# A change to a kernel

A Trainium2 kernel in raw Bass for eight cores. Each change is traced through the code before it is run; then its result is given, and at the end why.

## The inputs

From the reference program:

~~~python
kernel_name = 'mk_macaron_d2_jaxref_r8_9ea596'
~~~

The reference program's inputs, by name, type and shape, before any split over the cores:

~~~text
L0_attn_x: float32 [32, 256, 128]
L0_attn_w_qkv: float32 [384, 128]
L0_attn_w_proj: float32 [128, 128]
L0_attn_b_proj: float32 [128]
L0_ffn_W_r: float32 [128, 128]
L0_ffn_W_k: float32 [128, 128]
L0_ffn_W_v: float32 [128, 128]
L0_ffn_mu_r: float32 [128]
L0_ffn_mu_k: float32 [128]
L1_attn_W_qkv: float32 [128, 3072]
L1_attn_b_qkv: float32 [3072]
L1_attn_W_out: float32 [1024, 128]
L1_attn_b_out: float32 [128]
L1_ffn_weight: float32 [128, 128]
L1_ffn_alpha: float32 [1]
L1_ffn_bias: float32 [128]
~~~

## The kernel

This version passes the check below. Parts that the changes do not touch are left out, as marked.

~~~python
from contextlib import ExitStack
import numpy as np
import concourse.bass as bass
import concourse.mybir as mybir
from concourse.bass_utils import run_bass_kernel_spmd
F32 = mybir.dt.float32
F32R = mybir.dt.float32r
ALU = mybir.AluOpType
ACT = mybir.ActivationFunctionType
AX_X = mybir.AxisListType.X
CORES = 8
BATCH, S, C = 32, 256, 128
NB = BATCH // CORES
P = 128
J = S // P
H, D = 16, 64
HD = H * D
PAIRS = H // 2
# ... lines 19 to 31 left out
NEVER = 1e6
DVE_PIECES = (0, 1, 4, 5)
NORM, UPDATE = "dve", "dve"
WARM_GAP, WARM_SHARE = 0.3, 0.6
# ... lines 36 to 41 stand in the diff
    if value > 0:
        eng.wait_ge(sem, value)
class Pair:
    def __init__(self, n):
        self.n = n
        self.b, self.pr = divmod(n, PAIRS)
        self.slot = n % 2
        self.at = n % SLOTS
# ... lines 50 to 54 left out
def macaron_kernel(nc, x_in, w_qkv0, w_proj0, b_proj0, W_r, W_k, W_v, mu_r, mu_k,
                   W_qkv1, b_qkv1, W_out1, b_out1, w_tern, alpha, bias_tern, pos_t, x_out):
    ctx = ExitStack()
    with ctx:
        def sb(name, shape, dt=F32):
            return ctx.enter_context(nc.sbuf_tensor(name, shape, dt))
        def sem(name):
            return ctx.enter_context(nc.semaphore(name))
        def sems(prefix, names):
            return {n: sem(f"{prefix}_{n}") for n in names.split()}
        x = sb("x", [P, NB, J, C])
        ident, ones = sb("ident", [P, P]), sb("ones", [P, P])
        stats = sb("stats", [P, NB, J, 6])
        moments = sb("moments", [P, NB, J, 2])
        var_eps, rstd = sb("var_eps", [P, NB, J]), sb("rstd", [P, NB, J])
        minus_half = sb("minus_half", [P, J])
        w_raw = sb("w_raw", [P, 8, P])
        FR, FK, FV, WQ, WK, WV, WP, TW = range(8)
        wT = sb("wT", [P, 8, P])
        wr_prev, wk_prev = sb("wr_prev", [P, P]), sb("wk_prev", [P, P])
        w_A = sb("w_A", [P, P])
        mu_rows = sb("mu_rows", [2, P])
        mu = sb("mu", [P, 4])
        bqkv_rows = sb("bqkv_rows", [3 * PAIRS, P])
# ... lines 79 to 85 stand in the diff
        work = sb("work", [P, NB, WORK])
        def tile(at, count):
            return work[:, :, at * S:(at + count) * S]
# ... lines 89 to 107 left out
        o_odd, odd_sum = sb("o_odd", [P, 2, J, C]), sb("odd_sum", [P, 2, J, C])
        w1_raw = sb("w1_raw", [P, 3 * HD])
        p1 = w1_raw[:, 0:4 * J * S].rearrange("p (s h c q) -> p s h c q", s=2, h=2, c=J)
        def bank(name, width=1):
            return ctx.enter_context(nc.psum_tensor(name, [P, 512 * width], F32))
        bank0, bank12, bank3, bank45, bank6, bank7 = (
            bank(name, width) for name, width in (("bank0", 1), ("bank12", 2), ("bank3", 1), ("bank45", 2),
                                                  ("bank6", 1), ("bank7", 1)))
        banks = [bank0, bank12[:, 0:512], bank12[:, 512:1024], bank3, bank45[:, 0:512], bank45[:, 512:1024],
                 bank6, bank7]
        def halves(b, w=C):
            return banks[b][:, 0:J * w].rearrange("p (j c) -> p j c", j=J)
        def two(ap):
            return ap.rearrange("p (j c) -> p j c", j=J)
# ... lines 122 to 130 left out
        x_flat = x[:, :, :, :].rearrange("p b j c -> p b (j c)")
        N_CONSTS = 4
        MU_BANK, FR_BANK, FKV_BANK, ATTN0_BANK, TERN_BANK, BQKV_BANK = 2, 6, 3, 3, 3, 3
# ... lines 134 to 172 left out
        def setup_pe(pe):
# ... lines 174 to 176 left out
            pe.transpose(banks[MU_BANK][:, 0:2], mu_rows[:, :], ident[0:2, 0:2]).then_inc(u["mu_ready"], 1)
            pe.transpose(banks[FR_BANK][:, 0:P], w_raw[:, FR, :], ident[:, :]).then_inc(u["ffn_wT_ready"], 1)
            for i, k in enumerate((FK, FV)):
                mm = pe.transpose(banks[FKV_BANK][:, i * P:(i + 1) * P], w_raw[:, k, :], ident[:, :])
            mm.then_inc(u["ffn_wT_ready"], 1)
        def setup_dve(dve):
            dve.wait_ge(u["mu_ready"], 1)
            dve.tensor_copy(mu[:, 0:2], banks[MU_BANK][:, 0:2]).then_inc(u["mu_ready"], 1)
            dve.tensor_scalar(mu[:, 2:4], banks[MU_BANK][:, 0:2], -1.0, 1.0, ALU.mult, ALU.add).then_inc(u["mu_ready"], 1)
            dve.wait_ge(u["mu_ready"], 3)
            dve.wait_ge(u["ffn_wT_ready"], 1)
            for out, share in ((wT[:, FR, :], mu[:, 0:1]), (wr_prev[:, :], mu[:, 2:3])):
                dve.tensor_scalar(out, banks[FR_BANK][:, 0:P], share, None, ALU.mult).then_inc(u["ffn_w_ready"], 1)
        def setup_act(act):
            act.wait_ge(u["mu_ready"], 3)
            act.wait_ge(u["ffn_wT_ready"], 2)
            for out, share in ((wT[:, FK, :], mu[:, 1:2]), (wk_prev[:, :], mu[:, 3:4])):
                act.activation(out, banks[FKV_BANK][:, 0:P], ACT.Copy, scale=share).then_inc(u["ffn_w_ready"], 1)
            act.activation(wT[:, FV, :], banks[FKV_BANK][:, P:2 * P], ACT.Copy, scale=0.25).then_inc(u["ffn_w_ready"], 1)
        N_FFN_W = 5
        def attn0_w_pe(pe):
            pe.wait_ge(u["attn0_w_loaded"], 16 * 2)
            pe.wait_ge(u["ffn_w_ready"], N_FFN_W)
            pe.matmul(banks[ATTN0_BANK][:, 0:P], w_raw[:, WQ, :], w_raw[:, WK, :], start=True, stop=True)
# ... lines 201 to 210 stand in the diff
        def attn0_w_act(act):
            at = banks[ATTN0_BANK]
            act.wait_ge(u["attn0_wT_ready"], 1)
            act.activation(w_A[:, :], at[:, 0:P], ACT.Copy, scale=ATTN0_SCALE).then_inc(u["attn0_w_ready"], 1)
            act.copy(wT[:, WV:WP + 1, :].rearrange("p k c -> p (k c)"), at[:, P:3 * P]).then_inc(u["attn0_w_ready"], 1)
        def tern_abs_dve(dve):
            dve.wait_ge(u["tern_w_loaded"], 16 * 2)
            dve.tensor_reduce(tern[:, 0:1], w_raw[:, TW, :], AX_X, ALU.add,
                              apply_absolute_value=True).then_inc(u["tern_abs"], 1)
        def tern_w_dve(dve):
            at = banks[TERN_BANK]
            count = [0]
            def chained(ins):
                count[0] += 1
# ... lines 225 to 238 stand in the diff
        PIECE = 512
        PIECES = 2 * HD // PIECE
        def w1_piece(i):
# ... lines 242 to 255 left out
        VO_BANK, HALF_PAIRS = 3, PAIRS // 2
        def vo_heads(i):
            half, par = divmod(i, 2)
            return slice(half * PAIRS + par, (half + 1) * PAIRS, 2)
        def vo_turn_pe(half):
            def run(pe):
# ... lines 262 to 266 left out
                for i in range(HALF_PAIRS):
                    at = 2 * HD + (half * HALF_PAIRS + i) * P
                    mm = pe.transpose(banks[VO_BANK][:, i * P:(i + 1) * P], w1_raw[:, at:at + P], ident[:, :])
# ... lines 270 to 310 left out
        def bqkv_act(act):
            act.wait_ge(u["bqkv_T_ready"], 1)
            act.copy(bqkv[:, :, :].rearrange("p z i -> p (z i)"),
                     banks[BQKV_BANK][:, 0:3 * PAIRS]).then_inc(u["bqk_ready"], 1)
        def bv_rows_pe(pe):
            pe.wait_ge(u["bqk_ready"], 1)
            for i in range(PAIRS):
                mm = pe.matmul(banks[BQKV_BANK][:, P:2 * P], bqkv[:, 2, i:i + 1].to_broadcast([P, P]), wout[:, i, :],
                               start=(i == 0), stop=(i == PAIRS - 1))
            mm.then_inc(u["bv_rows_ready"], 1)
        def bout_dve(dve):
            dve.wait_ge(u["bias_loaded"], 16 * 3)
            dve.wait_ge(u["bv_rows_ready"], 1)
            dve.tensor_tensor(bout_b[:, :], bout_b[:, :], banks[BQKV_BANK][:, P:2 * P],
                              ALU.add).then_inc(u["bout_ready"], 1)
        LN = "stats moments var_ready rstd xn_ready t_ready"
        LN_PLAN = (("dve", "stats", 0.57), ("dve", "moments", 0.34), ("pool", "deviation", 1.05),
                   (NORM, "normalise", 1.6 if NORM == "pool" else 0.72), ("pe", "turn", 0.22))
        BIAS_PLAN = (("pool", "bias", 0.74, SIDE),)
        def ln_stats(dve, q, s):
            for j in range(J):
                dve.bn_stats(stats[:, s, j, :], x[:, s, j, :]).then_inc(q["stats"], 1)
        def ln_moments(dve, q, s):
            for j in range(J):
                dve.wait_ge(q["stats"], J * s + j + 1)
                dve.bn_aggr(moments[:, s, j, :], stats[:, s, j, :]).then_inc(q["moments"], 1)
        def ln_deviation(pool, q, s):
            pool.wait_ge(q["moments"], J * (s + 1))
            pool.tensor_scalar(var_eps[:, s, :], moments[:, s, :, 1], EPS, None, ALU.add).then_inc(q["var_ready"], 1)
            pool.wait_ge(q["var_ready"], s + 1)
            pool.tensor_tensor(rstd[:, s, :], var_eps[:, s, :], minus_half[:, :], ALU.pow).then_inc(q["rstd"], 1)
        def ln_normalise(dve, q, s):
            dve.wait_ge(q["rstd"], s + 1)
            for j in range(J):
# ... lines 345 to 351 stand in the diff
            for j in range(J):
                pe.wait_ge(q["xn_ready"], J * s + j + 1)
                mm = pe.transpose(out[:, j, :], xn[:, s, j, :], ident[:, :])
            mm.then_inc(q["t_ready"], 1)
        CHAIN_BANKS = ([(0, 1)] * 5, [(4, 6)] * 5, [(7, 7)] * 5, [(5, 5)] * AWAY + [(7, 7)] * (5 - AWAY))
        def bank_a(s, at):
            return banks[CHAIN_BANKS[s][at][0]][:, 0:S]
        def bank_b(s, at):
            return banks[CHAIN_BANKS[s][at][1]][:, S:2 * S]
# ... lines 361 to 444 left out
        def attn0_layer(at, q, before):
# ... lines 446 to 450 left out
            def pe(eng, step, s):
                A, B = CHAIN_BANKS[s][at]
# ... lines 453 to 494 left out
            def act(eng, step, s):
                A, B = CHAIN_BANKS[s][at]
# ... lines 497 to 507 left out
                elif step == "exp":
                    eng.wait_ge(q["max_ready"], s + 1)
                    for j in range(J):
                        eng.activation(prob[:, s, j * S:(j + 1) * S], halves(B, S)[:, j, :], ACT.Exp,
                                       bias=nmax0[:, s, j:j + 1],
                                       accum_out=den0[:, s, j:j + 1]).then_inc(q["exp_ready"], 1)
                elif step == "turned probs":
                    eng.wait_ge(q["pT_ready"], s + 1)
                    eng.copy(probT[:, s, :], banks[A][:, :]).then_inc(q["pT_copied"], 1)
                elif step == "divide":
                    eng.wait_ge(q["den_ready"], s + 1)
                    eng.wait_ge(q["o_ready"], s + 1)
                    for j in range(J):
                        eng.activation(two(orow[:, s, :])[:, j], two(bank_b(s, at))[:, j], ACT.Copy,
                                       scale=rden0[:, s, j:j + 1]).then_inc(q["o_copied"], 1)
            def dve(eng, step, s):
                if step == "stats":
                    eng.wait_ge(before["updated"], s + 1)
# ... lines 526 to 537 left out
                elif step == "update":
                    eng.wait_ge(q["y_ready"], s + 1)
                    eng.wait_ge(q["bias_added"], s + 1)
                    eng.tensor_tensor(x_flat[:, s, :], x_flat[:, s, :], bank_b(s, at), ALU.add).then_inc(q["updated"], 1)
            def pool(eng, step, s):
                if step == "deviation":
                    ln_deviation(eng, q, s)
                elif step == "normalise":
                    ln_normalise(eng, q, s)
# ... lines 547 to 560 stand in the diff
                    eng.wait_ge(q["xT_ready"], s + 1)
                    for j in range(J):
                        mm = eng.matmul(two(bank_b(s, at))[:, j, :], xT[:, s, 1 + j * P:1 + (j + 1) * P], wT[:, TW, :],
                                        start=True, stop=True)
                    mm.then_inc(q["y_ready"], 1)
            def act(eng, step, s):
                eng.wait_ge(q["t_ready"], s + 1)
                eng.copy(xT[:, s, 1:1 + S], bank_a(s, at)).then_inc(q["xT_ready"], 1)
            def dve(eng, step, s):
                if step == "stats":
                    eng.wait_ge(before["updated"], s + 1)
# ... lines 572 to 591 stand in the diff
            PLAN = LN_PLAN + (("act", "high", 0.38), ("dve", "low", 0.48))
            def pe(eng, step, s):
                enter_banks(eng, s, at)
                turn_tokens(eng, q, s, two(bank_a(s, at)))
            def act(eng, step, s):
                eng.wait_ge(q["t_ready"], s + 1)
# ... lines 598 to 604 stand in the diff
                elif step == "normalise":
                    ln_normalise(eng, q, s)
                elif step == "low":
                    eng.wait_ge(q["x_hi_ready"], s + 1)
                    eng.tensor_tensor(x_lo[:, s, :], bank_a(s, at), x_hi[:, s, :].bitcast(F32),
# ... lines 610 to 618 left out
        a_b = sems("ab", LN + " bias_added xT_ready xA_ready v_ready xA_copied v_copied s_ready "
                              "max_ready exp_ready pT_ready pT_copied den_ready o_ready o_copied y_ready updated")
        t_d = sems("td", LN + " bias_added xT_ready y_ready updated")
        s_e = sems("se", LN + " x_hi_ready x_lo_ready")
        t_f = sems("tf", LN + " bias_added xT_ready y_ready updated")
        layer_sems = (f_a, a_b, f_c, t_d, s_e)
        layers = (ffn_layer(0, f_a, None), attn0_layer(1, a_b, f_a), ffn_layer(2, f_c, a_b), tern_layer(3, t_d, f_c),
# ... lines 626 to 632 stand in the diff
        def apart(t):
            return t.n >= APART_FROM
        def o_bank(t, par):
            return 7 if par and apart(t) else 6
# ... lines 637 to 648 stand in the diff
        def misc_use(t, place):
            for pr, at, what, part, back in MISC_USES:
                if (pr, at) == (t.pr, place) and in_misc(what, t.b - back):
                    return what, part, t.b - back
            return None
        def misc_before(t, place):
            at = [use[:2] for use in MISC_USES].index((t.pr, place)) + len(MISC_USES) * t.b
            for before in range(at - 1, -1, -1):
                b, k = divmod(before, len(MISC_USES))
                _, _, what, part, back = MISC_USES[k]
# ... lines 659 to 674 stand in the diff
        def has_part(engine, name, t):
            if name in ("misc 0", "misc 1"):
                use = misc_use(t, int(name[-1]))
# ... lines 678 to 689 stand in the diff
                return t.exists and not on_dve(t, 1)
            return t.exists
# ... lines 692 to 698 stand in the diff
                return MISC_US[misc_use(t, int(name[-1]))[0]]
            return PART_US["act", "misc"] if engine == "act" else PART_US["dve", "tern"]
        def done(engine, name, n):
            return part_end.get((engine, name, n), NEVER) + HOPS[engine] if n >= 0 else 0.0
        def odd_done(n):
            return done(*(("dve", "odd") if n >= 0 and on_dve(Pair(n), 1) else ("act", "divide odd")), n)
        def misc_done(engine, use):
            return misc_end.get((engine, *use), NEVER) + HOPS[engine]
        def misc_freed(t, place):
            before = misc_before(t, place)
# ... lines 709 to 740 stand in the diff
            if name == "project":
                return max(loaded, done("dve", "sums", n - 1), done("dve", "rest of queries", n - 1),
                           ended.get((SPLITS, PIECES - 1), NEVER) + HOPS["dve"])
            if name == "sums":
                return max(done("act", "split queries", n), done("pool", "rest of keys", n - 2),
# ... lines 746 to 770 left out
            if name == "weigh even":
                free_at = done("dve", "even", n - 1) if n > APART_FROM else odd_done(n - 1)
                return max(done("act", "exp", n), free_at, ended.get((VO, VO_GROUPS), NEVER),
                           misc_done("act", ("values", J * (t.pr // PG) + J - 1, b)))
            if name == "weigh odd":
                free_at = odd_done(n - 1) if apart(t) else done("dve", "even", n)
                if n == APART_FROM:
                    free_at = max(free_at, *(ended.get((s, END), NEVER) + HOPS["dve"] for s in range(NB)))
# ... lines 779 to 784 stand in the diff
                b_2, pr_2 = divmod(n - b - 2, PAIRS - 1)
                return max(done("dve", "odd", n), done("pool", "add odd", b_2 * PAIRS + pr_2))
            return done("act", "divide odd", n)
        ATTN0_W, TERN_W, SPLITS, BIASES, ZEROS, VO = range(NB, NB + 6)
        PARTS = [("pe", "maxima", "turn maxima"), ("pe", "weigh even", "weigh odd"),
                 ("pe", "misc 0", "misc 1"), ("pe", "scores"), ("pe", "project"),
# ... lines 791 to 797 stand in the diff
        CHAINS = LOOP + len(PARTS)
        chain_plan = [[(at, *planned) for at, layer in enumerate(layers) for planned in layer["plan"][s]] for s in range(NB)]
# ... lines 800 to 806 stand in the diff
            ("dve", w1_lo(i), 0.75, SIDE) if i in DVE_PIECES else ("pool", w1_lo(i), 1.3, SIDE))])
        chain_plan.append([(0, *planned) for planned in (
            ("pe", bqkv_pe, 0.1), ("act", bqkv_act, 0.2), ("pe", bv_rows_pe, 1.8), ("dve", bout_dve, 0.3))])
# ... lines 810 to 813 left out
                ("pe", vo_pe(i), 1.2), ("act", vo_hi_act(i), 0.59), ("dve", vo_lo_dve(i), 0.72))])
        for engine, *names in PARTS:
            chain_plan.append([(n, engine, name, part_us(engine, name, Pair(n))) for n in range(LAST_STEP + 1)
# ... lines 817 to 823 stand in the diff
        place, last = [0] * CHAINS, [None] * CHAINS
        ready = [*STARTS, *LOADED] + [0.0] * len(PARTS)
        ended, part_end, misc_end, pe_us = {}, {}, {}, []
        def passed(s, layer, step):
            return (layer, step) not in {planned[::2][:2] for planned in chain_plan[s][place[s]:]}
        def could_begin(s):
# ... lines 830 to 836 left out
            if (s, layer, step) == (0, 0, "keys"):
                begin = max(begin, FIRST_WEIGHTS)
            for chain, at in after.get((s, layer, step), ()):
                begin = max(begin, ended.get((chain, at), NEVER) + HOPS["dve"])
# ... lines 841 to 847 stand in the diff
            return s >= LOOP and chain_plan[s][place[s]][1:3] in (("pe", "maxima"), ("pe", "scores"))
        def order(s):
            layer, engine, step = chain_plan[s][place[s]][:3]
# ... lines 851 to 880 left out
        at, seen = 0.0, False
        for k, (begin, s, layer, step) in enumerate(chain_steps["pe"]):
# ... lines 883 to 900 left out
                    step(eng)
        def o_head(t, par):
            return banks[o_bank(t, par)][:, 0:J * VW].rearrange("p (j w) -> p j w", j=J)
        def wait_o_read(eng, t, par):
            if par == 0 or t.pr == PAIRS - 1:
                wait(eng, q["x_added"], added(t.n - 1) + J * (par + 1) if t.n >= 0 else 0)
            else:
                wait(eng, q["odd_divided"], J * (t.n - t.b) + J if t.n >= 0 else 0)
        def attn1_pe(eng):
            def project(t):
                if t.pr == 0:
# ... lines 912 to 914 left out
                wait(eng, q["k_sum_ready"], t.n)
                wait(eng, q["q_lo_ready"], t.n)
                cols = slice(t.pr * P, (t.pr + 1) * P)
                for z in range(2):
# ... lines 919 to 921 left out
                    mm = eng.matmul(out, wqk_lo[:, z, cols], x_hi[:, t.b, :], start=False, stop=True)
                mm.then_inc(q["qk_ready"], 1)
            def row_max(t):
# ... lines 925 to 929 left out
                wait(eng, q["mT_copied"], t.n)
                for j in range(J):
                    for par, r in enumerate(HALF):
                        mm = eng.matmul(halves(MAX_BANK[par], S)[:, j, :], q_hi[r, t.at, j * P:(j + 1) * P],
                                        k_hi[r, t.at, :], start=True, stop=True)
                        if j == J - 1:
                            mm.then_inc(q["max_scored"], 1)
            def turn_maxima(t):
                eng.wait_ge(q["max_ready"], t.n + 1)
                eng.transpose(banks[MAX_BANK[0]][0:2 * J, 0:P], nm1[:, t.slot, :], ident[:, :]).then_inc(q["mT_ready"], 1)
            def scores(t):
                if t.n == 0:
                    eng.wait_ge(s_e["x_lo_ready"], 2)
                    eng.wait_ge(layer_sems[AWAY - 1]["updated"], NB)
# ... lines 944 to 948 left out
                for c in range(J):
# ... lines 950 to 952 left out
                    for i, (k_part, q_part) in enumerate(terms):
                        for par, r in enumerate(HALF):
                            mm = eng.matmul(halves(S_BANK[par], S)[:, c, :], k_part[r], q_part[r], start=(i == 0),
                                            stop=(i == len(terms) - 1))
                            if c == J - 1 and i == len(terms) - 1:
                                mm.then_inc(q["scores_ready"], 1)
            def weigh(t, par):
# ... lines 960 to 963 left out
                if par == 0 and t.pr % PG == 0:
                    eng.wait_ge(q["v_copied"], t.b * VG + J * (t.pr // PG + 1))
                if apart(t):
                    if t.n == APART_FROM and par == 1:
                        eng.wait_ge(s_e["x_lo_ready"], NB)
                    wait_o_read(eng, t.back(1), par if t.n > APART_FROM else 1)
# ... lines 970 to 973 left out
                for j in range(J):
                    for c in range(J):
                        mm = eng.matmul(o_head(t, par)[:, j, :], p1[:, t.slot, par, c, j * P:(j + 1) * P],
                                        v1[:, c, 2 * t.pr + par, :], start=(c == 0), stop=(c == J - 1))
                mm.then_inc(q["pv_ready"], 1)
            def misc(t, place):
                what, part, b = misc_use(t, place)
                before = misc_before(t, place)
# ... lines 982 to 984 left out
                else:
                    last, last_part, last_b = before
                    if last == "values":
                        eng.wait_ge(q["v_copied"], last_b * VG + last_part + 1)
# ... lines 989 to 995 stand in the diff
                    g, j = divmod(part, J)
                    heads = slice(g * HG, (g + 1) * HG)
                    toks = slice(j * P, (j + 1) * P)
                    out = banks[MISC][:, :]
# ... lines 1000 to 1002 left out
                    eng.matmul(out, lo, wvo_hi[:, heads, :].rearrange("p h c -> p (h c)"), start=False, stop=True).then_inc(q["v_ready"], 1)
                elif what == "tern turn":
# ... lines 1005 to 1011 stand in the diff
                        mm = eng.matmul(halves(MISC)[:, j, :], xT[:, b, 1 + j * P:1 + (j + 1) * P], wT[:, TW, :],
                                        start=True, stop=True)
                    mm.then_inc(t_f["y_ready"], 1)
            def part(name, t):
                if name == "maxima":
# ... lines 1017 to 1030 left out
        def attn1_act(eng):
            def exp(t):
                eng.wait_ge(q["scores_ready"], 2 * (t.n + 1))
                wait(eng, q["pv_ready"], 2 * (t.n - 1))
                eng.activation(p1[:, t.slot, :, :, :].rearrange("p h c q -> p (h c q)"), bank45[:, :], ACT.Exp,
                               scale=ATTN1_SCALE).then_inc(q["exp_ready"], 1)
            def misc(t, place):
                what, part, b = misc_use(t, place)
                if what == "values":
                    g, j = divmod(part, J)
                    eng.wait_ge(q["v_ready"], b * VG + part + 1)
# ... lines 1042 to 1044 left out
                else:
                    eng.wait_ge(t_f["t_ready"], b + 1)
                    eng.copy(xT[:, b, 1:1 + S], banks[MISC][:, 0:S]).then_inc(t_f["xT_ready"], 1)
            def divide_odd(t):
                eng.wait_ge(q["rden_ready"], 2 * (t.n + 1))
                k = t.n - t.b
                wait(eng, q["odd_added"], k - 1)
                for j in range(J):
                    eng.activation(o_odd[:, k % 2, j, :], o_head(t, 1)[:, j, 0:C], ACT.Copy,
                                   scale=rden1[:, t.slot, 1, j:j + 1]).then_inc(q["odd_divided"], 1)
            def part(name, t):
                if name == "turned maxima":
                    eng.wait_ge(q["mT_ready"], t.n + 1)
                    wait(eng, m_placed[t.slot], 32 * (t.n // 2))
                    eng.copy(m_rows[:, t.slot, :], banks[MAX_BANK[0]][0:2 * J, 0:P]).then_inc(q["mT_copied"], 1)
# ... lines 1060 to 1065 left out
                elif name == "split keys":
                    eng.wait_ge(q["k_sum_ready"], t.n + 1)
                    wait(eng, q["scores_ready"], 2 * (t.n - SLOTS + 1))
                    eng.copy(k_hi[:, t.at, :], k_sum[:, t.slot, :]).then_inc(q["k_hi_ready"], 1)
                elif name == "split queries":
# ... lines 1071 to 1073 left out
                    wait(eng, q["scores_ready"], 2 * (t.n - SLOTS + 1))
                    eng.activation(q_hi[:, t.at, :], halves(QK_BANK, S)[:, 0, :], ACT.Identity,
                                   bias=bqk[:, 0, t.pr:t.pr + 1]).then_inc(q["q_hi_ready"], 1)
# ... lines 1077 to 1082 stand in the diff
                eng.reciprocal(rden1[:, t.slot, par, :], o_head(t, par)[:, :, C]).then_inc(q["rden_ready"], 1)
# ... lines 1084 to 1110 stand in the diff
                elif name == "rest of queries":
                    eng.wait_ge(q["q_hi_ready"], t.n + 1)
                    eng.scalar_tensor_tensor(out=q_lo[:, t.at, :], in0=halves(QK_BANK, S)[:, 0, :],
# ... lines 1114 to 1120 stand in the diff
                    eng.wait_ge(q["q_hi_ready"], t.n + 1)
                    wait(eng, q["k_lo_ready"], t.n - 1)
                    wait(eng, q["k_hi_ready"], t.n - 1)
                    eng.scalar_tensor_tensor(out=k_sum[:, t.slot, :], in0=halves(QK_BANK, S)[:, 1, :],
                                             scalar=bqk[:, 1, t.pr:t.pr + 1], in1=pos[:, :], op0=ALU.add,
                                             op1=ALU.add).then_inc(q["k_sum_ready"], 1)
                elif name in ("even", "odd"):
# ... lines 1128 to 1135 stand in the diff
            wait(eng, q["scores_ready"], 2 * (t.n - SLOTS + 1))
            eng.tensor_tensor(k_lo[:, t.at, :], k_sum[:, t.slot, :], k_hi[:, t.at, :].bitcast(F32),
                              ALU.subtract).then_inc(q["k_lo_ready"], 1)
        def attn1_pool(eng):
            def part(name, t):
# ... lines 1141 to 1144 left out
                    rest_of_keys(eng, t)
                elif name == "add odd":
                    k = t.n - t.b
# ... lines 1148 to 1154 stand in the diff
                                      odd_sum[:, t.b % 2] if t.pr else bout_b[:, :].unsqueeze(1).to_broadcast([P, J, C]),
                                      ALU.add).then_inc(q["odd_added"], 1)
                elif name == "deviation":
# ... lines 1158 to 1165 stand in the diff
                if name == "place maxima":
                    eng.wait_ge(q["mT_copied"], t.n + 1)
                    wait(eng, q["scores_ready"], 2 * (t.n - 1))
                    if t.n == 0:
                        eng.wait_ge(u["max_at_ready"], 3)
                    for par, row in enumerate((0, D)):
                        eng.dma_start(max_row[row:row + 1, t.slot, :].bitcast(F32).rearrange("o (j p) -> o j p", j=J),
# ... lines 1173 to 1180 stand in the diff
        @block.sync
        def _(sp):
            setup_sync(sp)
            run_chains(sp, "sp", attn1_sync(sp))
            sp.wait_ge(stored, 16 * NB)
# ... lines 1186 to 1226 left out
~~~

## The check

Each version is built for the chip and then run in the instruction-level simulator with its race detector on. The run must end, and the outputs must be finite and agree with the reference within bounds. A version can fail by a data race, a semaphore race, a deadlock, NaN or inf, wrong values, a read of memory that it has not written, or a refusal by the build. The simulator fills memory that was never written with NaN and refuses most reads of bytes that still belong to an earlier tile. The race detector takes semaphore waits and drains, with what follows from them, as order. Queue order serves between TensorE's matmuls and transposes, except in the row-tile case below; on another engine it does not order a compute instruction's write after an earlier compute instruction's read, whatever the distance. It also counts as data races, when nothing orders them, two engines on one PSUM bank and 32-partition quadrant, reads included; two matmuls from different row tiles of one tiling mode into one bank and quadrant; and two Pool instructions in which different Q7 cores both read or both write the same 16 partitions, the cores being counted from each operand's start partition. A wait on an engine's compute instruction covers its earlier compute instructions. Most reads of SBUF or PSUM bytes last written under another tensor's name are refused, padding included.

## Change 1, to the kernel above

~~~diff
--- before.py
+++ after.py
@@ -36,6 +36,7 @@
 AWAY = 2
 SIDE = True
 SLOTS = 4
+STAGES = (0.0, 0.0, 0.0, 0.0, 0.0, 0.0, 3.0, 3.0, 3.0, 3.0, 5.0, 5.0, 5.0, 6.0, 6.0, 6.0, 6.0, 6.0)
 SWITCH, STICK = 0.14, 0.5
 APART_FROM = 14
 def wait(eng, sem, value):
@@ -79,7 +80,7 @@
         bproj_b, bout_b, btern_b = sb("bproj_b", [P, C]), sb("bout_b", [P, C]), sb("btern_b", [P, C])
         alpha_b = sb("alpha_b", [P, 1])
         tern = sb("tern", [P, 4])
-        tern_neg = sb("tern_neg", [P, P])
+        tern_neg, tern_w = sb("tern_neg", [P, P]), sb("tern_w", [P, P])
         xn = sb("xn", [P, NB, J, C])
         xT = sb("xT", [P, NB, 1 + S])
         WORK = 8 * S
@@ -201,10 +202,8 @@
             for i, k in enumerate((WV, WP)):
                 mm = pe.transpose(banks[ATTN0_BANK][:, (i + 1) * P:(i + 2) * P], w_raw[:, k, :], ident[:, :])
             mm.then_inc(u["attn0_wT_ready"], 1)
-        def tern_w_pe(pe):
+        def tern_sum_pe(pe):
             pe.wait_ge(u["attn0_w_ready"], 2)
-            pe.wait_ge(u["tern_w_loaded"], 16 * 2)
-            pe.transpose(banks[TERN_BANK][:, 0:P], w_raw[:, TW, :], ident[:, :]).then_inc(u["tern_wT_ready"], 1)
             pe.wait_ge(u["tern_abs"], 1)
             pe.matmul(banks[TERN_BANK][:, P:P + 1], ones[:, :], tern[:, 0:1], start=True, stop=True
                       ).then_inc(u["tern_sum"], 1)
@@ -225,14 +224,20 @@
                 ins.then_inc(u["tern_chain"], 1)
                 dve.wait_ge(u["tern_chain"], count[0])
             dve.wait_ge(u["tern_sum"], 1)
-            dve.wait_ge(u["tern_wT_ready"], 1)
             chained(dve.tensor_scalar(tern[:, 1:2], at[:, P:P + 1], 1.0 / (C * C), 0.7, ALU.mult, ALU.mult))
             chained(dve.tensor_scalar(tern[:, 2:3], tern[:, 1:2], -1.0, None, ALU.mult))
-            chained(dve.tensor_scalar(tern_neg[:, :], at[:, 0:P], tern[:, 2:3], None, ALU.is_lt))
-            chained(dve.scalar_tensor_tensor(out=wT[:, TW, :], in0=at[:, 0:P], scalar=tern[:, 1:2],
+            chained(dve.tensor_scalar(tern_neg[:, :], w_raw[:, TW, :], tern[:, 2:3], None, ALU.is_lt))
+            chained(dve.scalar_tensor_tensor(out=tern_w[:, :], in0=w_raw[:, TW, :], scalar=tern[:, 1:2],
                                              in1=tern_neg[:, :], op0=ALU.is_gt, op1=ALU.subtract))
-            dve.tensor_scalar(wT[:, TW, :], wT[:, TW, :], alpha_b[:, 0:1], 0.5, ALU.mult,
-                              ALU.mult).then_inc(u["tern_w_ready"], 1)
+            chained(dve.tensor_reduce(tern[:, 3:4], tern_w[:, :], AX_X, ALU.add))
+            chained(dve.tensor_scalar(tern[:, 2:3], tern[:, 3:4], -1.0 / C, None, ALU.mult))
+            chained(dve.tensor_scalar(tern_w[:, :], tern_w[:, :], tern[:, 2:3], alpha_b[:, 0:1], ALU.add, ALU.mult))
+        def tern_turn_pe(pe):
+            pe.wait_ge(u["tern_chain"], 7)
+            pe.transpose(banks[TERN_BANK][:, 0:P], tern_w[:, :], ident[:, :]).then_inc(u["tern_wT_ready"], 1)
+        def tern_turned_act(act):
+            act.wait_ge(u["tern_wT_ready"], 1)
+            act.activation(wT[:, TW, :], banks[TERN_BANK][:, 0:P], ACT.Copy, scale=0.5).then_inc(u["tern_w_ready"], 1)
         def late_setup_pool(pool):
             pool.wait_ge(u["bias_loaded"], 16 * 3)
             pool.tensor_scalar(btern_b[:, :], btern_b[:, :], 0.5, None, ALU.mult).then_inc(u["btern_ready"], 1)
@@ -345,7 +350,6 @@
                 dve.tensor_scalar(xn[:, s, j, :], x[:, s, j, :], moments[:, s, j, 0:1], rstd[:, s, j:j + 1],
                                   ALU.subtract, ALU.mult).then_inc(q["xn_ready"], 1)
         def add_bias(pool, q, s, row):
-            pool.wait_ge(q["xn_ready"], J * (s + 1))
             pool.tensor_tensor(x[:, s], x[:, s], row[:, :].unsqueeze(1).to_broadcast([P, J, C]),
                                ALU.add).then_inc(q["bias_added"], 1)
         def turn_tokens(pe, q, s, out):
@@ -547,14 +551,29 @@
                 elif step == "bias":
                     if s == 0:
                         eng.wait_ge(u["bias_loaded"], 16 * 3)
+                    eng.wait_ge(q["xn_ready"], J * (s + 1))
                     add_bias(eng, q, s, bproj_b)
             return dict(plan=[PLAN] * NB, pe=pe, act=act, dve=dve, pool=pool)
+        def turn_x(pe, s, out):
+            for j in range(J):
+                mm = pe.transpose(out[:, j, :], x[:, s, j, :], ident[:, :])
+            return mm
+        def tern_update(dve, q, s, y):
+            dve.wait_ge(q["y_ready"], s + 1)
+            dve.wait_ge(q["rstd"], s + 1)
+            dve.wait_ge(q["bias_added"], s + 1)
+            for j in range(J):
+                dve.scalar_tensor_tensor(out=x[:, s, j, :], in0=y[:, j, :], scalar=rstd[:, s, j:j + 1],
+                                         in1=x[:, s, j, :], op0=ALU.mult, op1=ALU.add).then_inc(q["updated"], 1)
         def tern_layer(at, q, before):
-            PLAN = LN_PLAN + BIAS_PLAN + (("act", "turned", 0.38), ("pe", "project", 0.45), ("dve", "update", 0.42))
+            PLAN = (("pe", "turn", 0.22, SIDE), ("dve", "stats", 0.57), ("act", "turned", 0.38, SIDE),
+                    ("pool", "bias", 0.74, SIDE), ("dve", "moments", 0.34), ("pe", "project", 0.45, SIDE),
+                    ("pool", "deviation", 1.05), ("dve", "update", 0.7))
             def pe(eng, step, s):
                 if step == "turn":
                     enter_banks(eng, s, at)
-                    turn_tokens(eng, q, s, two(bank_a(s, at)))
+                    eng.wait_ge(before["updated"], s + 1)
+                    turn_x(eng, s, two(bank_a(s, at))).then_inc(q["t_ready"], 1)
                 elif step == "project":
                     if s == 0:
                         eng.wait_ge(u["tern_w_ready"], 1)
@@ -572,20 +591,16 @@
                     ln_stats(eng, q, s)
                 elif step == "moments":
                     ln_moments(eng, q, s)
-                elif step == "normalise":
-                    ln_normalise(eng, q, s)
                 elif step == "update":
-                    eng.wait_ge(q["y_ready"], s + 1)
-                    eng.wait_ge(q["bias_added"], s + 1)
-                    eng.tensor_tensor(x_flat[:, s, :], x_flat[:, s, :], bank_b(s, at), ALU.add).then_inc(q["updated"], 1)
+                    tern_update(eng, q, s, two(bank_b(s, at)))
             def pool(eng, step, s):
                 if step == "deviation":
                     ln_deviation(eng, q, s)
-                elif step == "normalise":
-                    ln_normalise(eng, q, s)
                 elif step == "bias":
                     if s == 0:
                         eng.wait_ge(u["btern_ready"], 1)
+                    eng.wait_ge(q["t_ready"], s + 1)
+                    eng.wait_ge(q["stats"], J * (s + 1))
                     add_bias(eng, q, s, btern_b)
             return dict(plan=[PLAN] * NB, pe=pe, act=act, dve=dve, pool=pool)
         def split_layer(at, q, before):
@@ -598,7 +613,7 @@
                 eng.copy(x_hi[:, s, :], bank_a(s, at)).then_inc(q["x_hi_ready"], 1)
             def dve(eng, step, s):
                 if step == "stats":
-                    eng.wait_ge(before["updated"], s + 1)
+                    eng.wait_ge(before["updated"], J * (s + 1))
                     ln_stats(eng, q, s)
                 elif step == "moments":
                     ln_moments(eng, q, s)
@@ -626,7 +641,7 @@
                   split_layer(4, s_e, t_d))
         q = sems("b", "qk_ready q_hi_ready q_lo_ready k_sum_ready k_hi_ready k_lo_ready v_ready v_copied "
                       "max_scored max_ready mT_ready mT_copied scores_ready exp_ready pv_ready rden_ready x_added "
-                      "odd_divided odd_added updated")
+                      "odd_divided odd_added")
         m_placed = [sem(f"b_m_placed{i}") for i in range(2)]
         stored = sem("x_stored")
         QK_BANK, MAX_BANK, MISC, S_BANK = 0, (1, 2), 3, (4, 5)
@@ -637,12 +652,12 @@
         def on_dve(t, par):
             return par == 0 or t.pr == PAIRS - 1
         def added(n):
-            return J * (n + 1 + (n + 1) // PAIRS)
+            return J * (n + 1) + (J + 1) * ((n + 1) // PAIRS)
         HALF = (slice(0, D), slice(D, P))
         VG = J * G
-        MISC_USES = [(0, 0, "tern turn", 0, 2), (0, 1, "values", 7, 1), (1, 0, "tern project", 0, 2)] + [
-            (1 + k, 1, "values", k, 0) for k in range(7)]
-        FINISH_AT, NORMALISE_AT = 6, 7
+        MISC_USES = [(0, 1, "values", 7, 1)] + [(1 + k, 1, "values", k, 0) for k in range(5)] + [
+            (6, 0, "tern turn", 0, 1), (6, 1, "values", 5, 0), (7, 0, "tern project", 0, 1), (7, 1, "values", 6, 0)]
+        FINISH_AT = 6
         def in_misc(what, b):
             return 0 <= b < NB
         LAST_STEP = (NB + 1) * PAIRS + 3
@@ -659,16 +674,15 @@
                 if in_misc(what, b - back):
                     return what, part, b - back
             return None
-        STAGE = {"project": 0, "sums": 0, "split keys": 0, "split queries": 0, "rest of keys": 0,
-                 "rest of queries": 0, "maxima": 3, "turn maxima": 3,
-                 "turned maxima": 3, "place maxima": 3, "scores": 5, "exp": 5,
-                 "weigh even": 5, "weigh odd": 6, "even": 6, "odd": 6, "divide odd": 6, "add odd": 6}
+        STAGE = dict(zip(("project", "sums", "split keys", "split queries", "rest of keys", "rest of queries",
+                          "maxima", "turn maxima", "turned maxima", "place maxima", "scores", "exp",
+                          "weigh even", "weigh odd", "even", "odd", "divide odd", "add odd"), STAGES))
         PART_US = {("pe", "maxima"): 0.25, ("pe", "weigh"): 0.9, ("pe", "scores"): 0.97, ("pe", "project"): 0.71,
                    ("pe", "turn"): 0.11,
                    ("act", "exp"): 1.0, ("act", "turned"): 0.27, ("act", "split"): 0.38, ("act", "misc"): 0.59,
                    ("dve", "rest"): 0.48, ("dve", "maxima"): 1.22, ("dve", "even"): 0.9, ("dve", "odd"): 0.15,
-                   ("act", "divide"): 0.6, ("pool", "add"): 0.75, ("dve", "finish"): 1.3, ("dve", "sums"): 0.48,
-                   ("dve", "normalise"): 0.72, ("dve", "tern"): 0.42,
+                   ("act", "divide"): 0.6, ("pool", "add"): 0.75, ("dve", "finish"): 0.91, ("dve", "sums"): 0.48,
+                   ("dve", "tern"): 0.7,
                    ("pool", "rest"): 0.75, ("pool", "deviation"): 1.05, ("pool", "bias"): 0.75, ("sp", "place"): 0.9,
                    ("sp", "store"): 0.5}
         MISC_US = {"values": 0.71, "tern turn": 0.25, "tern project": 0.45}
@@ -678,12 +692,8 @@
                 if engine == "dve":
                     return bool(use) and use[0] == "tern project"
                 return bool(use) and (engine == "pe" or use[0] != "tern project")
-            if name in ("finish", "deviation"):
+            if name in ("finish", "deviation", "bias"):
                 return t.pr == FINISH_AT and 0 <= t.b - 1 < NB
-            if name == "normalise":
-                return t.pr == NORMALISE_AT and 0 <= t.b - 1 < NB
-            if name == "bias":
-                return bool(misc_use(t, 0)) and misc_use(t, 0)[0] == "tern turn"
             if name == "store":
                 return bool(misc_use(t, 0)) and misc_use(t, 0)[0] == "tern project"
             if name in ("divide odd", "add odd"):
@@ -692,7 +702,7 @@
         HOPS = dict(zip(("pe", "act", "dve", "pool", "sp"), HOPS_IN))
         def part_us(engine, name, t):
             if name == "odd" and on_dve(t, 1):
-                return PART_US["dve", "even"]
+                return PART_US["dve", "even"] + 0.44
             if name[:4] != "misc":
                 return PART_US[engine, name.split()[0]]
             if engine == "pe":
@@ -709,32 +719,32 @@
             if before is None:
                 return ended.get((VO, VO_GROUPS), NEVER) + HOPS["dve"]
             return misc_done("dve" if before[0] == "tern project" else "act", before)
+        def b_at(b):
+            return (b + 1) * PAIRS + FINISH_AT
         def misc_ready(engine, t, place):
             what, part, b = misc_use(t, place)
             if engine == "act" and what == "values" and b > 0:
                 return max(misc_done("pe", (what, part, b)), done("pe", "weigh odd", (b - 1) * PAIRS + (part // J + 1) * PG - 1))
             if engine == "dve":
-                return max(misc_done("pe", (what, part, b)), done("pool", "bias", t.n - 1))
+                return max(misc_done("pe", (what, part, b)), done("pool", "bias", b_at(b)), done("pool", "deviation", b_at(b)))
             if engine != "pe":
                 return misc_done("pe", (what, part, b))
             free_at = misc_freed(t, place)
             if what == "values":
                 return max(free_at, ended.get((b, END), NEVER) + HOPS["dve"])
             if what == "tern turn":
-                return max(free_at, done("dve", "normalise", (b + 1) * PAIRS + NORMALISE_AT))
+                return max(free_at, done("dve", "odd", (b + 1) * PAIRS - 1))
             return max(free_at, misc_done("act", ("tern turn", 0, b)))
         def part_ready(engine, name, t):
             n, b = t.n, t.b
             if name in ("misc 0", "misc 1"):
                 return misc_ready(engine, t, int(name[-1]))
             if name == "finish":
-                return max(done("dve", "odd", b * PAIRS - 1), done("pool", "add odd", b * PAIRS - 2))
+                return done("dve", "odd", b * PAIRS - 1)
             if name == "deviation":
                 return done("dve", "finish", n)
-            if name == "normalise":
-                return done("pool", "deviation", n - NORMALISE_AT + FINISH_AT)
             if name == "bias":
-                return done("dve", "normalise", (b - 1) * PAIRS + NORMALISE_AT)
+                return max(done("dve", "finish", n), misc_done("pe", ("tern turn", 0, b - 1)))
             if name == "store":
                 return done("dve", "misc 0", n)
             loaded = ended.get((b, END), NEVER) + HOPS["dve"]
@@ -779,6 +789,8 @@
                 return max(done("act", "exp", n), free_at)
             if name == "even":
                 return done("pe", "weigh even", n)
+            if name == "odd" and on_dve(t, 1):
+                return max(done("pe", "weigh odd", n), done("pool", "add odd", n - 1))
             if name == "odd":
                 return done("pe", "weigh odd", n)
             if name == "divide odd":
@@ -791,7 +803,7 @@
                  ("act", "misc 0", "misc 1"), ("act", "divide odd"), ("act", "exp"), ("act", "turned maxima"),
                  ("act", "split queries"), ("act", "split keys"),
                  ("dve", "rest of queries"), ("dve", "maxima"), ("dve", "even", "odd"),
-                 ("dve", "misc 0", "finish", "normalise"), ("dve", "sums"),
+                 ("dve", "misc 0", "finish"), ("dve", "sums"),
                  ("pool", "rest of keys"), ("pool", "add odd"), ("pool", "bias", "deviation"),
                  ("sp", "place maxima"), ("sp", "store")]
         LOOP = NB + 6
@@ -800,7 +812,8 @@
         chain_plan.append([(0, *planned) for planned in (
             ("pe", attn0_w_pe, 0.45), ("act", attn0_w_act, 0.66))])
         chain_plan.append([(0, *planned) for planned in (
-            ("dve", tern_abs_dve, 0.2), ("pe", tern_w_pe, 0.25), ("dve", tern_w_dve, 1.7),
+            ("dve", tern_abs_dve, 0.3), ("pe", tern_sum_pe, 0.11), ("dve", tern_w_dve, 2.0),
+            ("pe", tern_turn_pe, 0.11), ("act", tern_turned_act, 0.3),
             ("pool", late_setup_pool, 0.6))])
         chain_plan.append([(i, *planned) for i in range(PIECES) for planned in (
             ("act", w1_hi_act(i), 0.59),
@@ -817,7 +830,7 @@
                                for name in names if has_part(engine, name, Pair(n))])
         END = len(layers) - 1
         after = {(0, 1, "queries"): [(ATTN0_W, 0)], (0, 3, "project"): [(TERN_W, 0)],
-                 (0, 3, "bias"): [(TERN_W, 0)], (TERN_W, 0, tern_w_pe): [(ATTN0_W, 0)],
+                 (0, 3, "bias"): [(TERN_W, 0)], (TERN_W, 0, tern_sum_pe): [(ATTN0_W, 0)],
                  (BIASES, 0, bqkv_pe): [(TERN_W, 0)], (VO, 0, chain_plan[VO][0][2]): [(BIASES, 0)], (3, AWAY, "turn"): [(2, END)]}
         chain_steps = {name: [] for name in ("pe", "act", "dve", "pool", "sp")}
         free = dict.fromkeys(chain_steps, 0.0)
@@ -841,7 +854,7 @@
             return begin
         IN_STEP = dict(pe=("turn maxima", "maxima", "scores", "weigh odd", "misc 0", "project", "misc 1", "weigh even"),
                        act=("misc 0", "split queries", "turned maxima", "exp", "divide odd", "split keys", "misc 1"),
-                       dve=("sums", "rest of queries", "maxima", "even", "odd", "misc 0", "finish", "normalise"),
+                       dve=("sums", "rest of queries", "maxima", "even", "odd", "misc 0", "finish"),
                        pool=("rest of keys", "add odd", "bias", "deviation"), sp=("place maxima", "store"))
         in_rows = [False]
         def rows(s):
@@ -989,7 +1002,7 @@
                     elif last == "tern turn":
                         eng.wait_ge(t_f["xT_ready"], last_b + 1)
                     elif last == "tern project":
-                        eng.wait_ge(t_f["updated"], last_b + 1)
+                        eng.wait_ge(t_f["updated"], J * (last_b + 1))
                 if what == "values":
                     if part == 0:
                         eng.wait_ge(s_e["x_lo_ready"], b + 1)
@@ -1005,7 +1018,10 @@
                     if b == NB - 1:
                         for _ in range(KEEP_WARM):
                             eng.transpose(banks[S_BANK[0]][:, 0:P], ident[:, :], ident[:, :])
-                    turn_tokens(eng, t_f, b, halves(MISC))
+                    for j in range(J):
+                        eng.wait_ge(q["x_added"], added((b + 1) * PAIRS - 1) - (J - 1 - j))
+                        mm = eng.transpose(halves(MISC)[:, j, :], x[:, b, j, :], ident[:, :])
+                    mm.then_inc(t_f["t_ready"], 1)
                 else:
                     eng.wait_ge(t_f["xT_ready"], b + 1)
                     for j in range(J):
@@ -1077,6 +1093,12 @@
             return part
         def attn1_dve(eng):
             def divide(t, par):
+                start = added(t.n - 1) + J * par
+                if par and on_dve(t, par):
+                    eng.wait_ge(q["odd_added"], (PAIRS - 1) * (t.b + 1))
+                    eng.wait_ge(q["x_added"], start)
+                    eng.tensor_tensor(x[:, t.b], x[:, t.b], odd_sum[:, t.b % 2], ALU.add).then_inc(q["x_added"], 1)
+                    start += 1
                 eng.wait_ge(q["pv_ready"], 2 * t.n + par + 1)
                 if par:
                     wait(eng, q["odd_divided"], J * (t.n - t.b - 1))
@@ -1084,27 +1106,21 @@
                 if not on_dve(t, par):
                     return
                 eng.wait_ge(q["rden_ready"], 2 * t.n + par + 1)
-                wait(eng, q["x_added"], added(t.n - 1) + J * par)
+                wait(eng, q["x_added"], start)
                 for j in range(J):
                     eng.scalar_tensor_tensor(out=x[:, t.b, j, :], in0=o_head(t, par)[:, j, 0:C],
                                              scalar=rden1[:, t.slot, par, j:j + 1], in1=x[:, t.b, j, :],
                                              op0=ALU.mult, op1=ALU.add).then_inc(q["x_added"], 1)
             def finish(b):
-                eng.wait_ge(q["odd_added"], (PAIRS - 1) * (b + 1))
-                eng.wait_ge(q["x_added"], added((b + 1) * PAIRS - 1))
-                eng.tensor_tensor(x[:, b], x[:, b], odd_sum[:, b % 2], ALU.add).then_inc(q["updated"], 1)
-                eng.wait_ge(q["updated"], b + 1)
-                ln_stats(eng, t_f, b)
+                for j in range(J):
+                    eng.wait_ge(q["x_added"], added((b + 1) * PAIRS - 1) - (J - 1 - j))
+                    eng.bn_stats(stats[:, b, j, :], x[:, b, j, :]).then_inc(t_f["stats"], 1)
                 ln_moments(eng, t_f, b)
             def reduce(t):
                 eng.wait_ge(q["max_scored"], 2 * (t.n + 1))
                 wait(eng, q["mT_ready"], t.n - 1)
                 eng.tensor_reduce(nm1[:, t.slot, :], bank12[:, :].rearrange("p (i k) -> p i k", k=S), AX_X, ALU.max,
                                   negate=True).then_inc(q["max_ready"], 1)
-            def tern_update(b):
-                eng.wait_ge(t_f["y_ready"], b + 1)
-                eng.wait_ge(t_f["bias_added"], b + 1)
-                eng.tensor_tensor(x[:, b], x[:, b], halves(MISC), ALU.add).then_inc(t_f["updated"], 1)
             def part(name, t):
                 if name == "maxima":
                     reduce(t)
@@ -1114,7 +1130,7 @@
                                              scalar=bqk[:, 0, t.pr:t.pr + 1], in1=q_hi[:, t.at, :].bitcast(F32),
                                              op0=ALU.add, op1=ALU.subtract).then_inc(q["q_lo_ready"], 1)
                 elif name == "misc 0":
-                    tern_update(t.b - 2)
+                    tern_update(eng, t_f, t.b - 1, halves(MISC))
                 elif name == "sums":
                     if t.n == 0:
                         eng.wait_ge(u["attn1_b_loaded"], 16 * 4)
@@ -1128,8 +1144,6 @@
                     divide(t, int(name == "odd"))
                 elif name == "finish":
                     finish(t.b - 1)
-                elif name == "normalise":
-                    ln_normalise(eng, t_f, t.b - 1)
             return part
         def rest_of_keys(eng, t):
             eng.wait_ge(q["k_hi_ready"], t.n + 1)
@@ -1148,7 +1162,7 @@
                     eng.wait_ge(q["odd_divided"], J * (k + 1))
                     if t.pr == 0:
                         eng.wait_ge(u["bout_ready"], 1)
-                        wait(eng, q["updated"], t.b - 1)
+                        wait(eng, q["x_added"], added((t.b - 1) * PAIRS - 1) if t.b > 1 else 0)
                     else:
                         eng.wait_ge(q["odd_added"], k)
                     eng.tensor_tensor(odd_sum[:, t.b % 2], o_odd[:, k % 2],
@@ -1158,8 +1172,10 @@
                     ln_deviation(eng, t_f, t.b - 1)
                     eng.wait_ge(t_f["rstd"], t.b)
                 elif name == "bias":
-                    add_bias(eng, t_f, t.b - 2, btern_b)
-                    eng.wait_ge(t_f["bias_added"], t.b - 1)
+                    eng.wait_ge(t_f["t_ready"], t.b)
+                    eng.wait_ge(t_f["stats"], J * t.b)
+                    add_bias(eng, t_f, t.b - 1, btern_b)
+                    eng.wait_ge(t_f["bias_added"], t.b)
             return part
         def attn1_sync(eng):
             def part(name, t):
@@ -1173,8 +1189,8 @@
                                       m_rows[par * J:(par + 1) * J, t.slot, :].bitcast(F32)
                                       ).then_inc(m_placed[t.slot], 16)
                 elif name == "store":
-                    b = t.b - 2
-                    eng.wait_ge(t_f["updated"], b + 1)
+                    b = t.b - 1
+                    eng.wait_ge(t_f["updated"], J * (b + 1))
                     eng.dma_start(xout_v[:, b, :], x_flat[:, b, :]).then_inc(stored, 16)
             return part
         block = ctx.enter_context(nc.Block())
~~~

### Trace

1. The hunks in order:
- `STAGES` tuple: the same stage numbers, zipped into `STAGE`.
- `tern_w` [P,P]: a new SBUF tensor of 512 B per partition.
- `tern_sum_pe` loses the raw transpose. `tern_w_dve` now works on `w_raw[:, TW, :]`, and `tern_turn_pe` and `tern_turned_act` use bank 3.
- `add_bias` loses its `xn_ready` wait; the attention step takes it over.
- `tern_layer` turns raw x, and `tern_update` multiplies by rstd and increments `updated` J times.
- The split layer waits for `J * (s + 1)`.
- The `q["updated"]` semaphore is removed, and `added(n)` becomes `J*(n+1) + (J+1)*((n+1)//PAIRS)`.
- `MISC_USES`, cost entries, readiness and chains: ternary work moves one batch earlier, and "normalise" goes.
- Last-pair `divide` adds `odd_sum` first and increments `x_added` once more. `finish`, "add odd", bias and store get new waits.

2. Ternary weights. The DVE has waited for `tern_w_loaded` 32 in `tern_abs_dve`, so `w_raw` has landed. The chain counts threshold 1, negation 2, `tern_neg` 3, `tern_w` 4, reduce 5, `-1/C` 6, add and multiply 7. PE waits for 7, which agrees. The reuse of `tern[:, 2:3]` at 6 follows the wait on its reader at 3. Row sums run over the input channel, so x@(W - rowmean) equals (x - mean)@W, and the halving happens on ACT. DVE read bank 3 at chain 1, before the transpose writes it; ACT reads it after `tern_wT_ready`. The wait in `bqkv_pe` is in left-out lines.

3. Ternary chain layer. Could bias change x while another engine reads it? Bias waits for `t_ready` s+1 and `stats` 2(s+1), which covers the PE transposes and both `bn_stats`. Update waits for `y_ready`, `rstd` and `bias_added`, then reads one PSUM operand, an SBUF pointer scalar and x. That is legal for VectorE. For s=0 it brings `updated` to 2, for s=3 to 8, and the split layer waits for 2 and 8. Rewriting `rstd[:, s]` in the split layer follows its stats, which follow all updates. Every wait names a step earlier in the same chain plan, so no cycle appears. The attention bias step has its own `xn_ready` wait.

4. Counts of `x_added`, with J=2 and PAIRS=8. Pairs 0 to 6 of batch 0 give 14. Pair 7 even gives 16. Pair 7 odd waits for `odd_added` 7 and `x_added` 16, adds `odd_sum` (17), waits for 17, and issues j=0 (18) and j=1 (19). `added(7)` = 16+3 = 19, so the totals agree. Batch 1: `added(14)` = 30+3 = 33, even gives 35, the sum 36, j=0 37, j=1 38, and `added(15)` = 38.

5. Consumers with the total. The ternary turn waits for 19-(1-j): 18 for x[:,b,0] and 19 for x[:,b,1], matching the writers. `finish` has the same values. "add odd" at b=2 waits for `added(7)` = 19, after the `odd_sum[:, 0]` read at 17. The final batch reaches `added(31)` = 64+12 = 76.

6. Consumers with an offset. `wait_o_read` is unchanged: `wait(eng, q["x_added"], added(t.n - 1) + J * (par + 1) ...)` for par 0 or a last pair. With par 0 and n=7 it waits for 14+2 = 16, the end of even. With par 1 and n=7 it waits for 14+4 = 18. Before the change the odd division ended at 18; now it ends at 19. At 18 only the sum and the j=0 division are known to be complete, and the j=1 instruction still reads `o_head(t, 1)[:, 1, 0:C]` from PSUM. For n=15 the wait is 37 against a last read of 38, and for n=23 it is one short again.

7. Who relies on it? `weigh` has the printed call `wait_o_read(eng, t.back(1), par if t.n > APART_FROM else 1)`. For t.n=16, par=1, it guards bank 7 before the new `o_head(t, 1)` matmuls, with value 37. For t.n < 14 both parities use bank 6, so even(8) must follow odd(7). That call is in left-out lines, but `wait_o_read` is the helper for this.

8. Does another wait cover j=1? At n=8, weigh even is in step 13 and odd(7) in step 13. After weigh odd(7), PE in step order takes project(13), misc 1 and weigh even(8). `project` waits for `k_sum_ready` 13 and `q_lo_ready` 13, DVE work of pair 12 from the previous step. misc 1 waits for ACT `v_copied`. `exp_ready` comes from ACT, whose exp waits for scores and `pv_ready`, not for this division. None of these is a DVE instruction later than odd(7). At n=16 a `turn maxima` wait in step 22 could cover odd(15), depending on scheduler lines left out; that does not help n=8.

9. Does the distance between j=0 and j=1 matter? The increment of 18 belongs to j=0, and a wait on it covers earlier DVE instructions, not the following one. The Trainium skill's PSUM page says two engines on one bank and quadrant collide whatever the address, so a PE write into bank 6 beside the DVE read of bank 6 is a conflict even at other columns.

10. Remaining places. Loop bias waits for `t_ready` t.b and `stats` 2·t.b for batch t.b-1, correct. Store waits for `updated` 2(b+1), and the MISC bank is reused after `J * (last_b + 1)`. Batch 3 turns at step 38 and projects at 39, within LAST_STEP 43. Deviation follows bias in its chain, and bias needs only finish and the turn, so no cycle shows.

11. Weighing. The new arithmetic and the ternary waits hold. The extra `x_added` increment leaves `wait_o_read` one short for a last pair's odd head, so the next matmuls into that accumulator bank are not ordered after the second division's read. The forecast is a data race in PSUM; the remaining doubt is whether unseen schedule lines or waits in `weigh` order it by another path.

Verdict before the run: it fails with a data race (chance of passing: 21 in 100).

### Result

The version failed with a data race.

~~~text
PsumBankConflict: PSUM bank conflict (core 0): PE WRITE(bank6) and the earlier DVE READ(bank6) both use PSUM bank 6, partitions 0-31, and nothing orders them: the earlier instruction is DVE instruction #246 and engine PE is only synchronized with DVE instructions through #245.
Prior Instruction I-3987 : DVE TensorScalarPtr out=[dt.float32@x_set+128:[[1024, 128], [1, 128]]] in=[dt.float32@bank6_set+129:[[512, 128], [1, 128]], dt.float32@rden1_set+7:[[8, 128], [1, 1]], dt.float32@x_set+128:[[1024, 128], [1, 128]]] op0=AluOpType.mult reverse0=False op1=AluOpType.add reverse1=False apply_transpose=False is_tensor_scalar_addr=False is_scalar_tensor_tensor=True is_tensor_tensor_scan=False negate_second_output=False  update:S[b_x_added]++1
Current Instruction I-1522 :  PE Matmult out=[dt.float32@bank6_set:[[512, 128], [1, 129]]] in=[dt.float32@v1_set:[[4128, 128], [1, 129]], dt.float32@w1_raw_set:[[3072, 128], [1, 128]]] start_tensor_calc=True stop_tensor_calc=False tile_size=(128, 128) tile_position=(0, 0) 
~~~

## Trying a fix

Steps 6 to 8 found this fault. DVE #246 is the j=1 division of odd(7): `bank6_set+129`, `rden1_set+7`, increment to 19. The PE write is weigh even(8); `wait_o_read` asks for 18, which covers only #245, the j=0 division. The same helper serves pairs 15 and 23.

~~~diff
--- before.py
+++ after.py
@@ -917,5 +917,5 @@
         def wait_o_read(eng, t, par):
             if par == 0 or t.pr == PAIRS - 1:
-                wait(eng, q["x_added"], added(t.n - 1) + J * (par + 1) if t.n >= 0 else 0)
+                wait(eng, q["x_added"], added(t.n - 1) + J * (par + 1) + par if t.n >= 0 else 0)
             else:
                 wait(eng, q["odd_divided"], J * (t.n - t.b) + J if t.n >= 0 else 0)
~~~

Parity 1 reaches this branch only for a last pair, so adding `par` gives 19, 38 and 57, the increments of the j=1 divisions; parity 0 keeps its counts. The DVE issues that division directly after the one already waited for, with no wait between, so no new deadlock should arise. Other printed offsets of `x_added` agree. The remaining risk is a later fault in the ternary work of the loop, which the first failure hid. Chance of passing: 87 in 100.

The patched version passed the check.

The pass confirms that waiting for the second division's increment closes the reported conflict; the patched version was not run on a chip. The patch cures the fault. It adds no order beyond the read it guards and keeps the whole change. It gives up only an overlap that was unsafe. The call that guards weigh even(8) is in left-out lines; that it uses `wait_o_read` is read from the message, which has PE synchronized only through #245, and from the pass. The failing run ended at the conflict of pairs 7 and 8 and says nothing of pairs 15 and 23, so their part of the repair rests on arithmetic.

## Why change 1 failed

The deciding rule is the check's and the Trainium skill's: two engines must not use one PSUM bank and quadrant with nothing to order them, whatever the address. Before the change a last pair's odd division ended at `added(t.n - 1) + 2 * J`, so the old value sufficed. The change puts the increment of the `odd_sum` addition ahead of the two divisions, so the second now ends one count later, and `wait_o_read` was not raised with it. The skill's PSUM page reports wrong read data and error 1004 when such accesses overlap; whether they overlap on a chip was not run.

The trace in hindsight. Step 6 decided it, and steps 7 to 9 led to the reported bank 6 pair. In step 3, "Every wait names a step earlier in the same chain plan" is not true: `project` also waits for `tern_w_ready`, and `bias` for `btern_ready`, both from the TERN_W chain, which the `after` entries order. Steps 7 and 8 rested on left-out lines of `weigh` and of the scheduler. The message settles that nothing there covers the j=1 read at pair 8. For pairs 15 and 23 the failing version waited for 37 against 38 and 56 against 57; whether another wait covered them was not run. The pass of the patched version bears out the count and shows no second fault in the ternary work.

To carry over. When a change adds an increment inside a counted sequence, recompute every wait that builds its value from an earlier total plus an offset, not only those that call the updated total. Compare each with the increment of the last access that the wait must cover, here the last read of the PSUM bank being reused.
